# A change to a kernel

A Trainium2 kernel in raw Bass. Each change is traced through the code before it is run; then its result is given, and at the end why.

## The inputs

From the reference program:

~~~python
kernel_name = 'mk_gnn_ffn_d1_gnn_r8_b538a9'
_drawn_inputs = setup_inputs
def setup_inputs(seed: int=0):
    np.random.seed(seed)
    _w = jnp.asarray
    def _rec_inputs():
        import jax
        import jax.numpy as jnp
        _gk = jax.random.key(seed)
        x = -6.415e-05 + 1 * jax.random.normal(jax.random.fold_in(_gk, 1), (2500, 512), jnp.float32)
        src = jax.random.randint(jax.random.fold_in(_gk, 2), (80000,), 0, 2500, jnp.int32)
        dst = jax.random.randint(jax.random.fold_in(_gk, 3), (80000,), 0, 2500, jnp.int32)
        _o = jnp.argsort(dst, stable=True)
        src = src[_o]
        dst = dst[_o]
        return (x, src, dst)
    x, src, dst = _rec_inputs()
    def _L0_gnn_setup():
        import jax, jax.numpy as jnp
        import numpy as np
        N_NODES = 2500
        key = jax.random.key(seed)
        ks = jax.random.split(key, 6)
        d = 512
        E = 80000
        x = jax.random.normal(ks[0], (N_NODES, d), dtype=jnp.float32)
        edge_index = jax.random.randint(ks[1], (2, E), 0, N_NODES, dtype=jnp.int64)
        s = 1.0 / np.sqrt(d)
        W1 = jax.random.uniform(ks[2], (d, d), jnp.float32, -s, s)
        b1 = jax.random.uniform(ks[3], (d,), jnp.float32, -s, s)
        W2 = jax.random.uniform(ks[4], (d, d), jnp.float32, -s, s)
        b2 = jax.random.uniform(ks[5], (d,), jnp.float32, -s, s)
        return {'x': x, 'edge_index': edge_index, 'W1': W1, 'b1': b1, 'W2': W2, 'b2': b2}
    _L0_gnn_all = _L0_gnn_setup()
    _L0_gnn_in = {k: v for k, v in _L0_gnn_all.items() if k in ('W1', 'b1', 'W2', 'b2')}
    del _L0_gnn_all
    def _L0_ffn_setup():
        import jax, jax.numpy as jnp
        import numpy as np
        B, L, D, H, E, K = (8, 1024, 512, 256, 8, 2)
        SCALE = 0.02
        key = jax.random.key(seed)
        ks = jax.random.split(key, 6)
        return {'x': jax.random.normal(ks[0], (B, L, D), dtype=jnp.float32), 'Wg': jax.random.normal(ks[1], (D, E), dtype=jnp.float32) * SCALE, 'W1': jax.random.normal(ks[2], (E, D, H), dtype=jnp.float32) * SCALE, 'b1': jax.random.normal(ks[3], (E, H), dtype=jnp.float32) * SCALE, 'W2': jax.random.normal(ks[4], (E, H, D), dtype=jnp.float32) * SCALE, 'b2': jax.random.normal(ks[5], (E, D), dtype=jnp.float32) * SCALE}
    _L0_ffn_all = _L0_ffn_setup()
    _L0_ffn_in = {k: v for k, v in _L0_ffn_all.items() if k in ('Wg', 'W1', 'b1', 'W2', 'b2')}
    del _L0_ffn_all
    return {'x': x, 'src': src, 'dst': dst, 'L0_gnn_W1': _L0_gnn_in['W1'], 'L0_gnn_b1': _L0_gnn_in['b1'], 'L0_gnn_W2': _L0_gnn_in['W2'], 'L0_gnn_b2': _L0_gnn_in['b2'], 'L0_ffn_Wg': _L0_ffn_in['Wg'], 'L0_ffn_W1': _L0_ffn_in['W1'], 'L0_ffn_b1': _L0_ffn_in['b1'], 'L0_ffn_W2': _L0_ffn_in['W2'], 'L0_ffn_b2': _L0_ffn_in['b2']}
def setup_inputs(seed=0):
    import zlib
    import numpy as np
    out = dict(_drawn_inputs(seed))
    spreads = {}
    factors = {'L0_gnn_b1': 8.0, 'L0_gnn_b2': 3.601, 'L0_ffn_b1': 36.336, 'L0_ffn_b2': 6.562}
    for name, (base, spread) in spreads.items():
        noise = np.random.default_rng([zlib.crc32(name.encode()), seed]).standard_normal(out[name].shape)
        drawn = base * np.exp(spread * noise) if base else spread * noise
        out[name] = jnp.asarray(drawn.astype(out[name].dtype))
    for name, factor in factors.items():
        out[name] = (out[name] * factor).astype(out[name].dtype)
    return out
~~~

## The kernel

This version passes the check below. Parts that the changes do not touch are left out, as marked.

~~~python
from contextlib import ExitStack
import concourse.bass as bass
from concourse import mybir
F32 = mybir.dt.float32
F32R = mybir.dt.float32r
F16 = mybir.dt.float16
BF16 = mybir.dt.bfloat16
I32 = mybir.dt.int32
U32 = mybir.dt.uint32
ALU = mybir.AluOpType
ACT = mybir.ActivationFunctionType
AX = mybir.AxisListType
N, D, E = 2500, 512, 80000
P = 125
T = N // P
KC = D // 128
# ... lines 17 to 19 left out
W = 20
NW = N // W
MW = W * T
HW = W // 2
MH = MW // 2
KS = 4
# ... lines 26 to 28 left out
G = 5
GN = N // G
# ... lines 31 to 35 left out
RING = 4
NE, H, HC = 8, 256, 2
B = 256
# ... lines 39 to 41 left out
NT = 2 * (NB + 1)
# ... lines 43 to 49 left out
def gnn_moe(nc, x, src, dst, gW1, gb1, gW2, gb2, Wg, eW1, eb1, eW2, eb2, out):
    ctx = ExitStack()
    with ctx:
        def sem(name):
            return ctx.enter_context(nc.semaphore(name))
        def allocator(stack):
            return lambda name, shape, dt: stack.enter_context(nc.sbuf_tensor(name, shape, dt))
        edge_rows = nc.dram_tensor("edge_rows", [ROWS, 2 * CH], F32).ap()
        spans_d = nc.dram_tensor("spans_d", [2, NCH], F32).ap()
        xt_d = nc.dram_tensor("xt_d", [N, D], F32).ap()
# ... lines 60 to 63 left out
        ident = keep("ident", [128, 128], F32)
# ... lines 65 to 68 left out
        Wg_sb = keep("Wg_sb", [128, KC, NE], F32)
        logits = keep("logits", [P, T, NE], F32)
# ... lines 71 to 73 left out
        sb = allocator(graph)
# ... lines 75 to 84 left out
        general.close()
        counts = sb("counts", [128, 2, T, GN], BF16)
        gather = ExitStack()
# ... lines 88 to 93 stand in the diff
        b1_col = sb("b1_col", [128, KC], F32)
        b2_row = sb("b2_row", [P, D], F32)
        key_w = sb("key_w", [128, NW, SL, 2], F16)
# ... lines 97 to 103 left out
        sb = allocator(early)
# ... lines 105 to 131 left out
        sb = allocator(late)
        hT_hi = sb("hT_hi", [128, KC, GN], F32R)
        hT_lo = sb("hT_lo", [128, KC, GN], F32R)
# ... lines 135 to 142 stand in the diff
        graph.close()
        ffn = ExitStack()
        sb = allocator(ffn)
# ... lines 146 to 179 left out
        sb = allocator(route)
        before = sb("before", [P, P], F16)
# ... lines 182 to 204 left out
        sb = allocator(work)
# ... lines 206 to 217 left out
        psum = ctx.enter_context(nc.psum_tensor("psum", [128, 8, 512], F32))
        WIN, AGG, SM = 0, 2, 6
        names = (
            "dst_in src_in next_blank next_in x_in_a x_in_b x_in_c x_in_d w1_in w2_in small_in tables spans_ready keys_ready "
            "spans_out spans_in rows_out idx_ready gathered rows_turned rows_used stats_ready std_ready xn_ready xn_hi_ready "
# ... lines 223 to 229 stand in the diff
            "ew_in_a ew_in_b w_hi_ready w_lo_ready eb_in b2_in_a b2_in_b xg_in_a xg_in_b xg_in_c x_now_ready turned xT_hi_ready xT_ready up_done "
            "gelu_ready he_ready down_done y0_taken y1_taken y_scaled waits_known rows_free y_out_a y_out_b").split()
        S = {n: sem(n) for n in names}
# ... lines 233 to 240 stand in the diff
        b2_in = [S["b2_in_a"], S["b2_in_b"]]
        def stepper(eng, s):
            count = [0]
            def step(ins):
                ins.then_inc(s, 1)
                count[0] += 1
                eng.wait_ge(s, count[0])
# ... lines 248 to 253 left out
        def _(sp):
            for cut in CUTS:
                sp.dma_start(dst_i[cut], dst.rearrange("(p e) -> p e", p=P)[cut]).then_inc(S["dst_in"], 16)
            for cut in CUTS:
                sp.dma_start(src_i[cut], src.rearrange("(p e) -> p e", p=P)[cut]).then_inc(S["src_in"], 16)
# ... lines 259 to 265 left out
            for t in range(T):
                if t == 4:
# ... lines 268 to 272 left out
                    for cut in CUTS:
                        sp.dma_start(edge_rows[0:NCH, :].rearrange("(p c) e -> p (c e)", p=P)[cut],
                                     edge_rows_sb[cut].rearrange("p c a e -> p (c a e)")).then_inc(S["rows_out"], 16)
                    sp.wait_ge(S["spans_out"], 16)
                    sp.dma_start(spans_b[:], spans_d.rearrange("(o a) c -> o a c", o=1).broadcast_to([NW, 2, NCH])).then_inc(S["spans_in"], 16)
                if t >= 4:
                    sp.wait_ge(S["xn_ready"], t - 3)
                for cut in CUTS:
                    sp.dma_start(x_in[cut, t % 4], x_tiles[cut, t]).then_inc(x_in_sems[t % 4], 16)
            sp.wait_ge(S["range_ready"], 2)
            sp.dma_start(range_d[:, 2 * NW:], flag_i[:]).then_inc(S["range_out"], 16)
            sp.wait_ge(S["range_out"], 16)
            sp.dma_start(range_row[:, 2 * NW:], range_d[:, 2 * NW:]).then_inc(S["range_in"], 16)
            sp.wait_ge(S["range_in"], 16)
            flag = sp.value_load(range_row[0:1, 2 * NW:], min_val=0, max_val=1)
            with sp.If(flag > 0):
                sp.wait_ge(S["bounds_ready"], 1)
                sp.dma_start(range_d[0, 0:2 * NW].rearrange("(w a) -> w a", a=2), span_i[:]).then_inc(S["bounds_out"], 16)
                sp.wait_ge(S["bounds_out"], 16)
                sp.dma_start(range_row[:, 0:2 * NW], range_d[:, 0:2 * NW]).then_inc(S["bounds_in"], 16)
# ... lines 293 to 300 left out
            def store(g, tiles):
                for q in tiles:
                    n = 4 * g + q
# ... lines 304 to 311 stand in the diff
                if e >= 2:
                    sp.wait_ge(S["w_hi_ready"], e - 1)
                    sp.wait_ge(S["w_lo_ready"], e - 1)
                sp.dma_start(w_raw[:, e % 2, 0].rearrange("p (k h) -> p k h", k=KC),
                             eW1[e].rearrange("(k p) h -> p k h", p=128)).then_inc(ew_in[e % 2], 16)
# ... lines 317 to 334 stand in the diff
                if it < G:
                    sp.wait_ge(S["counts_ready"], WG * (it + 1))
                    with sp.If(flag > 0):
# ... lines 338 to 345 stand in the diff
            sp.dma_start(eb1_col[:], eb1.rearrange("e (k p) -> p (e k)", p=128), allow_slow_non_contiguous=True).then_inc(S["eb_in"], 16)
            load_expert(3)
            load_expert(4)
            def load_bias(k):
# ... lines 350 to 353 left out
                sp.dma_start(b2_now[:, k % 2], eb2[bass.ds(expert, 1), :].broadcast_to([128, D])).then_inc(b2_in[k % 2], 16)
# ... lines 355 to 379 left out
        def _(pool):
# ... lines 381 to 402 left out
            cols = self_cols[:].rearrange("p (w h) -> p w h", w=W)
# ... lines 404 to 408 left out
            pool.iota(win_base[:], pattern=[[MH, 2], [MW, NW]], base=0, channel_multiplier=0, **small).then_inc(S["tables"], 1)
# ... lines 410 to 425 left out
            def split_low(e):
                pool.wait_ge(ew_in[e % 2], 32 * (e // 2 + 1))
                pool.wait_ge(S["w_hi_ready"], e + 1)
                pool.tensor_tensor(w1_lo[e][:], w_raw[:, e % 2, 0].rearrange("p (k h) -> p k h", k=KC), w1_hi[e][:].bitcast(F32), ALU.subtract)
                pool.tensor_tensor(w2_lo[e][:], w_raw[:, e % 2, 1].rearrange("p (k h) -> p k h", k=HC), w2_hi[e][:].bitcast(F32), ALU.subtract)\
                    .then_inc(S["w_lo_ready"], 1)
            pool.wait_ge(S["small_in"], 48)
            for g in range(G):
                for m in range(KC):
                    pool.wait_ge(S["relu_ready"], 4 * g + m + 1)
                    if m == 0 and g >= 1:
                        pool.wait_ge(S["mlp2_done"], 4 * g)
# ... lines 438 to 451 stand in the diff
            pool.iota(iota_p[:], pattern=[[0, 1]], base=1, channel_multiplier=1, **small)
            pool.iota(lane[:].rearrange("p (k i) -> p k i", i=4), pattern=[[0, NT // 4], [128, 4]], base=N + 1, channel_multiplier=1, **small)
            pool.iota(landed_before[:].rearrange("p (k two) -> p k two", two=2), pattern=[[32, (NB + 1) // 2], [0, 2]], base=0,
# ... lines 455 to 461 left out
            pool.affine_select(out=goes_on[:], in_=goes_on[:], compare_op=ALU.is_gt, fill=0.0, base=0,
                               pattern=[[0, NE], [1, T]], channel_multiplier=0).then_inc(S["route_tables"], 1)
# ... lines 464 to 469 left out
            def add_rows(k):
                pool.wait_ge(S["rows_free"], k + 1)
                for i in range(2):
                    pool.wait_ge(S["y_scaled"], 2 * k + i + 1)
# ... lines 474 to 479 stand in the diff
            for k in range(NB):
                if k == 0:
# ... lines 482 to 486 left out
        def _(act):
            step = stepper(act, S["act_step"])
            for n, (raw, s) in enumerate(((gW1, S["w1_in"]), (gW2, S["w2_in"]))):
# ... lines 490 to 492 left out
                if n == 0:
                    act.dma_start(Wg_sb[:], Wg.rearrange("(k p) e -> p k e", p=128)).then_inc(S["small_in"], 16)
                    act.dma_start(b1_col[:], gb1.rearrange("(k p) -> p k", p=128), allow_slow_non_contiguous=True).then_inc(S["small_in"], 16)
                    act.dma_start(b2_row[:], gb2.rearrange("(o n) -> o n", o=1).broadcast_to([P, D])).then_inc(S["small_in"], 16)
                    act.wait_ge(S["tables"], 2)
                    for t in range(T):
                        act.wait_ge(S["stats_ready"], t + 1)
                        act.activation(std1[:, t:t + 1], mv1[:, t, 1:2], ACT.Sqrt, bias=eps_t[0:P, 0:1]).then_inc(S["std_ready"], 1)
                        if t >= 1:
                            act.wait_ge(S["xn_ready"], t)
                            act.activation(xn_hi[:, t - 1], xn[:, (t - 1) % 2], ACT.Copy).then_inc(S["xn_hi_ready"], 1)
                    act.wait_ge(S["xn_ready"], T)
# ... lines 505 to 553 stand in the diff
                            w = WG * it + WP * part + j
                            act.wait_ge(S["win_done"], w + 1)
                            if part == 0 and j == 0 and it >= 2:
                                act.wait_ge(S["agg_done"], it - 1)
                            place = W * (WP * part + j)
                            act.activation(counts[:, it % 2, :, place:place + W],
                                           psum[:, WIN + j % 2, 0:MW].rearrange("p (w h) -> p h w", w=W),
                                           ACT.Copy).then_inc(S["counts_ready"], 1)
                        if 0 <= it - 3 and (part, j) == (2, 2):
# ... lines 563 to 589 stand in the diff
                for i in range(2):
                    act.wait_ge(S["turned"], 2 * k + i + 1)
                    act.activation(xT_hi[:, :, i * 128:(i + 1) * 128], psum[:, i].rearrange("p (c n) -> p c n", c=KC), ACT.Copy)\
                       .then_inc(S["xT_hi_ready"], 1)
            def take_block(k):
                act.wait_ge(xg_in[k % XB], 32 * (k // XB + 1))
                if k >= 1:
                    act.wait_ge(S["turned"], 2 * k)
                act.activation(x_now[:], xg[:, k % XB], ACT.Copy).then_inc(S["x_now_ready"], 1)
# ... lines 599 to 622 left out
        def _(dve):
# ... lines 624 to 639 left out
            def normalise_end(t):
# ... lines 641 to 644 left out
                ins = dve.tensor_scalar(xn[:, t % 2], x_in[:, t % 4], mv1[:, t, 0:1], rstd1[:, t:t + 1],
                                        ALU.subtract, ALU.mult)
                ins.then_inc(S["xn_ready"], 1)
            def find_windows():
# ... lines 649 to 653 left out
                for a in range(2):
                    ins = dve.tensor_scalar(slot_i[:, a], slot_iota[:], first[:, a:a + 1], None, ALU.add)
# ... lines 656 to 689 left out
            with dve.If(flag > 0):
# ... lines 691 to 728 left out
                dve.wait_ge(S["gen_stored"], NW + 1)
            def one_hots(w):
                if w >= RING:
                    dve.wait_ge(S["win_done"], w - RING + 1)
                for hot, iota, value, width in ((hot_key, iota_key, key_w, MH), (hot_lo, iota_lo, lo_w, 128)):
                    shape = [128, SL, width // 2, 2]
                    ins = dve.tensor_tensor(hot[:, w % RING].rearrange("p s (n two) -> p s n two", two=2),
# ... lines 736 to 738 left out
                ins.then_inc(S["hot_ready"], 1)
            def split_sums(g):
                if g == 0:
                    dve.wait_ge(S["w_split"], 2)
                for c in range(KC):
                    dve.wait_ge(S["hT_hi_ready"], 4 * g + c + 1)
                    dve.tensor_tensor(hT_lo[:, c], psum[:, AGG + c, 0:GN], hT_hi[:, c].bitcast(F32), ALU.subtract)\
# ... lines 746 to 757 stand in the diff
                dve.wait_ge(S["std2_ready"], n + 1)
# ... lines 759 to 771 stand in the diff
                    dve.max(top[:, n], logits[:, n]).then_inc(S["top_ready"], 1)
                for q in tiles:
# ... lines 774 to 780 stand in the diff
                        if it < G:
                            one_hots(WG * it + WP * part + j)
                        if 0 <= it - 3 and (part, j) == (3, 3):
                            gate_take(it - 3, (0, 1))
                        if 0 <= it - 3 and (part, j) == (4, 2):
# ... lines 786 to 806 stand in the diff
            for c in range(2):
                ins = dve.tensor_tensor(chosen[:, c], experts, topf[:, c].rearrange("p (n o) -> p n o", o=1).broadcast_to([P, T, NE]),
                                        ALU.is_equal)
            step(ins)
            dve.tensor_tensor(either[:], chosen[:, 0], chosen[:, 1], ALU.add).then_inc(S["chosen_ready"], 1)
# ... lines 812 to 829 left out
            for c in range(2):
                ins = dve.tensor_tensor(picked[:, c], chosen[:, c], slot_of[:].rearrange("p e n -> p n e"), ALU.mult)
# ... lines 832 to 841 left out
            def pair_over(ap, rows, width):
                return ap.rearrange("p n (o two) -> p n o two", o=1).broadcast_to([P, rows, width // 2, 2])
            dve.tensor_copy(dest_tile16[:], twice(dest_tile[:]))
            step(dve.scalar_tensor_tensor(dest_row[:], twice(dest_tile[:]), -128.0, twice(dest[:]), ALU.mult, ALU.add))
# ... lines 846 to 851 stand in the diff
            for n in range(0, 2 * T, SPREAD):
                dve.tensor_tensor(pairs(at_row[:, n:n + SPREAD]), row_pairs(iota_128[:], SPREAD),
# ... lines 854 to 884 left out
            def turned_low(k):
                for i in range(2):
                    dve.wait_ge(S["xT_hi_ready"], 2 * k + i + 1)
                    part = slice(i * 128, (i + 1) * 128)
# ... lines 889 to 923 left out
        def _(pe):
            mm = pe.matmul
# ... lines 926 to 936 left out
            with pe.If(flag > 0):
                pe.wait_ge(S["rows_used"], SL)
                for n, (v, j) in enumerate((v, j) for v in range(2) for j in range(CPP)):
                    ins = pe.transpose(psum[:, AGG + n // 4, 128 * (n % 4):128 * (n % 4) + P], edge_rows_sb[:, j, v], ident[0:P, 0:P])
# ... lines 941 to 944 left out
                bank = psum[:, WIN, 0:MW]
                pe.wait_ge(S["bounds_in"], 16)
                with pe.Fori(0, NW) as w:
# ... lines 948 to 951 left out
                    with pe.Fori(start, end) as c:
                        n = pe.snap(visit, min_val=0, max_val=NW * NCH)
                        pe.wait_ge(S["gen_ready"], n + 1)
                        mm(bank, gen_lo[:], gen_key[:], start=False, stop=False).then_inc(S["gen_free"], 1)
# ... lines 956 to 958 left out
            def window(w, j):
                free = {0: w, 1: w - 1}.get(j, w - 1)
                if free > 0:
                    pe.wait_ge(S["counts_ready"], free)
# ... lines 963 to 969 left out
            def sums(g, part):
# ... lines 971 to 974 left out
                for t in range(TP * part, TP * part + TP):
# ... lines 976 to 978 left out
                    for n, half in enumerate((xn_hi, xn_lo)):
                        for c in range(KC):
                            ins = mm(psum[:, AGG + c, 0:GN], half[:, t, c * 128:(c + 1) * 128], counts[0:P, g % 2, t],
                                     start=(t == 0 and n == 0), stop=(t == T - 1 and n == 1))
                if part == PARTS - 1:
                    ins.then_inc(S["agg_main"], 1)
                    with pe.If(flag > 0):
                        pe.wait_ge(S["rest_in"], 16 * (g + 1))
                        for t in range(T):
                            for half in (xn_hi, xn_lo):
                                for c in range(KC):
                                    mm(psum[:, AGG + c, 0:GN], half[:, t, c * 128:(c + 1) * 128], counts[0:P, g % 2, t],
                                       start=False, stop=(t == T - 1 and half is xn_lo), skip_group_check=True)
# ... lines 992 to 1001 stand in the diff
                cols = slice(m * 128, (m + 1) * 128)
# ... lines 1003 to 1024 stand in the diff
                for q in tiles:
                    n = 4 * g + q
# ... lines 1027 to 1036 stand in the diff
            def gate(g, tiles):
                for q in tiles:
                    n = 4 * g + q
                    pe.wait_ge(S["xt_T_ready"], n + 1)
                    for c in range(KC):
# ... lines 1042 to 1049 stand in the diff
                            window(WG * it + WP * part + j, j)
                        if 0 <= it - 3:
                            if (part, j) == (2, 2):
                                gate_turn(it - 3, (0, 1))
                            if (part, j) == (3, 0):
# ... lines 1055 to 1069 stand in the diff
            mm(psum[0:P, 0, 0:T * NE], before[:], choices, start=True, stop=True)
            mm(psum[0:P, 1, 0:T * NE], ones16[:], choices, start=True, stop=True).then_inc(S["ranked"], 1)
            pe.wait_ge(S["parts_ready"], 2)
            for n in range(2 * T):
                if n % SPREAD == 0:
                    pe.wait_ge(S["spread_ready"], n // SPREAD + 1)
                ins = mm(psum[:, 2, 0:2 * NT], at_row[:, n], token_part[:, n].rearrange("p a s -> p (a s)"),
                         start=(n == 0), stop=(n == 2 * T - 1))
            ins.then_inc(S["spread_done"], 1)
            def turn(k):
                pe.wait_ge(S["x_now_ready"], k + 1)
                for i in range(2):
                    for c in range(KC):
                        ins = pe.transpose(psum[:, i, c * 128:(c + 1) * 128], x_now[:, i, c * 128:(c + 1) * 128], ident[:])
                    ins.then_inc(S["turned"], 1)
            pe.wait_ge(S["score_parts"], 2)
            for n in range(2 * T):
                ins = mm(psum[:, 6, 0:2 * NT], at_row[:, n], token_part[:, n].rearrange("p a s -> p (a s)"),
                         start=(n == 0), stop=(n == 2 * T - 1))
            ins.then_inc(S["score_spread"], 1)
# ... lines 1090 to 1093 left out
            for e in range(NE):
                end = pe.value_load(end_i[0:1, e:e + 1], min_val=1, max_val=NB)
                pe.wait_ge(S["w_lo_ready"], e + 1)
                with pe.Fori(start, end) as k:
                    pe.wait_ge(S["xT_ready"], k * 2 + 2)
                    trio = [(w1_hi, xT_hi), (w1_lo, xT_hi), (w1_hi, xT_lo)]
                    for m in range(HC):
                        cols = slice(m * 128, (m + 1) * 128)
                        for c in range(KC):
                            for i, (w_, x_) in enumerate(trio):
                                ins = mm(psum[:, 2 + m, 0:B], w_[e][:, c, cols], x_[:, c], start=(c == 0 and i == 0),
# ... lines 1105 to 1108 left out
                    for m in range(HC):
                        pe.wait_ge(S["he_ready"], k * 2 + (m + 1))
                        for i in range(2):
                            if m == 0:
                                pe.wait_ge((S["y0_taken"], S["y1_taken"])[i], k + 1)
                            for n, (h_, w_) in enumerate(trio):
                                ins = mm(psum[:, 4 + i, :], h_[:, m, i * 128:(i + 1) * 128], w_[e][:, m],
# ... lines 1116 to 1124 left out
                    pe.sem_inc(S["turned"], 2)
# ... lines 1126 to 1145 left out
~~~

## The check

Each version is built for the chip and then run in the instruction-level simulator with its race detector on. The run must end, and the outputs must be finite and agree with the reference within bounds. A version can fail by a data race, a semaphore race, a deadlock, NaN or inf, wrong values, a read of memory that it has not written, or a refusal by the build. The simulator fills memory that was never written with NaN and refuses most reads of bytes that still belong to an earlier tile. The race detector takes semaphore waits and drains, with what follows from them, as order. Queue order serves between TensorE's matmuls and transposes, except in the row-tile case below; on another engine it does not order a compute instruction's write after an earlier compute instruction's read, whatever the distance. It also counts as data races, when nothing orders them, two engines on one PSUM bank and 32-partition quadrant, reads included; two matmuls from different row tiles of one tiling mode into one bank and quadrant; and two Pool instructions in which different Q7 cores both read or both write the same 16 partitions, the cores being counted from each operand's start partition. A wait on an engine's compute instruction covers its earlier compute instructions. Most reads of SBUF or PSUM bytes last written under another tensor's name are refused, padding included.

## Change 1, to the kernel above

~~~diff
--- before.py
+++ after.py
@@ -88,6 +88,9 @@
         slot_rows = allocator(gather)("slot_rows", [NW, SL, 2 * CH], F32)
         dst_next = allocator(gather)("dst_next", [P, 2, CPP * CH], I32)
         gather.close()
+        turned = ExitStack()
+        gate_x = allocator(turned)("gate_x", [128, 4, KC * P], F32)
+        turned.close()
         hot_key = sb("hot_key", [128, RING, SL, MH], F16)
         hot_lo = sb("hot_lo", [128, RING, SL, 128], F16)
         W1_hi, W1_lo, W2_hi, W2_lo = (sb(n, [128, KC, D], F32R) for n in ("W1_hi", "W1_lo", "W2_hi", "W2_lo"))
@@ -135,8 +138,8 @@
         h1 = sb("h1", [128, 2, GN], F32)
         h1_hi = sb("h1_hi", [128, KC, GN], F32R)
         h1_lo = sb("h1_lo", [128, KC, GN], F32R)
-        x_res = sb("x_res", [P, 2, D], F32)
-        x2 = sb("x2", [P, 2, D], F32)
+        x_res = sb("x_res", [P, 4, D], F32)
+        x2 = sb("x2", [P, 4, D], F32)
         xt = sb("xt", [P, 4, D], F32)
         ln2 = sb("ln2", [P, 2, 10], F32)
         late.close()
@@ -223,7 +226,7 @@
             "xn_lo_ready w_split flaws_ready flaws_done range_ready range_out range_in bounds_step bounds_ready bounds_out bounds_in "
             "gen_cleared gen_turned gen_taken gen_free gen_ready gen_win gen_half gen_split gen_stored gen_saved counts_in rest_in "
             "hot_ready win_done counts_ready counts_final agg_main agg_done hT_hi_ready hT_ready mlp1_done relu_ready h1_split "
-            "mlp2_done x2_ready std2_ready xt_ready res_in_a res_in_b res_sum x2_out_a x2_out_b xt_turned xt_T_ready gate_done "
+            "mlp2_done x2_ready std2_ready xt_ready res_in_a res_in_b res_in_c res_in_d res_sum x2_out_a x2_out_b x2_out_c x2_out_d xt_turned xt_T_ready gate_done "
             "gate_taken top_ready topi_ready dve_step act_step pool_step "
             "spare_out x2_landed route_tables chosen_ready ranked slots_known at_tile_ready parts_ready spread_ready spread_done tokens_ready "
             "shifted_ready exp_ready score_parts score_spread targets_ready "
@@ -233,8 +236,8 @@
         block = ctx.enter_context(nc.Block())
         x_tiles = x.rearrange("(p t) d -> p t d", t=T)
         x_in_sems = [S["x_in_a"], S["x_in_b"], S["x_in_c"], S["x_in_d"]]
-        res_in = [S["res_in_a"], S["res_in_b"]]
-        x2_out = [S["x2_out_a"], S["x2_out_b"]]
+        res_in = [S["res_in_" + c] for c in "abcd"]
+        x2_out = [S["x2_out_" + c] for c in "abcd"]
         ew_in = [S["ew_in_a"], S["ew_in_b"]]
         xg_in = [S["xg_in_" + c] for c in "abc"]
         y_out = [S["y_out_a"], S["y_out_b"]]
@@ -304,8 +307,8 @@
                     rows = slice(n * P, (n + 1) * P)
                     sp.wait_ge(S["xt_ready"], n + 1)
                     for cut in CUTS:
-                        sp.dma_start(out[rows, :][cut], x2[cut, q % 2]).then_inc(x2_out[q % 2], 16)
-                        sp.dma_start(xt_d[rows, :][cut], xt[cut, q]).then_inc(x2_out[q % 2], 16)
+                        sp.dma_start(out[rows, :][cut], x2[cut, q]).then_inc(x2_out[q], 16)
+                        sp.dma_start(xt_d[rows, :][cut], xt[cut, q]).then_inc(x2_out[q], 16)
             def group_counts(n, g):
                 return counts[:, g % 2], counts_d[n, :, :, g * GN:(g + 1) * GN]
             def load_expert(e):
@@ -317,18 +320,12 @@
                 sp.dma_start(w_raw[:, e % 2, 1].rearrange("p (k h) -> p k h", k=HC),
                              eW2[e].rearrange("(k p) h -> p k h", p=128)).then_inc(ew_in[e % 2], 16)
             sp.dma_start(out[N:N + PAD, :], x[0:PAD, :]).then_inc(S["spare_out"], 16)
-            for it in range(G + 3):
+            for it in range(G + 1):
                 if 0 <= it - 3:
                     store(it - 3, (2, 3))
-                if it == G + 1:
-                    sp.wait_ge(S["agg_done"], G)
-                    load_expert(0)
-                    load_expert(1)
-                if 0 <= it - 2 < G:
+                if 0 <= it - 2:
                     store(it - 2, (0, 1))
-                if it == G + 1:
-                    load_expert(2)
-                if 0 <= it - 1 < G:
+                if 0 <= it - 1:
                     with sp.If(flag > 0):
                         sp.wait_ge(S["agg_main"], it)
                         sp.dma_start(*group_counts(1, it - 1)).then_inc(S["rest_in"], 16)
@@ -338,8 +335,14 @@
                         sp.dma_start(*group_counts(0, it)).then_inc(S["counts_in"], 16)
                         sp.wait_ge(S["counts_in"], 16 * (it + 1))
                     sp.sem_inc(S["counts_final"], 1)
-            for b in range(2):
-                sp.wait_ge(x2_out[b], 64 * 2 * G)
+            sp.wait_ge(S["agg_done"], G)
+            load_expert(0)
+            load_expert(1)
+            store(G - 2, (2, 3))
+            store(G - 1, range(4))
+            load_expert(2)
+            for q in range(4):
+                sp.wait_ge(x2_out[q], 64 * G)
             sp.wait_ge(S["spare_out"], 16)
             sp.sem_inc(S["x2_landed"], 1)
             sp.wait_ge(S["gate_done"], T)
@@ -438,14 +441,11 @@
                     pool.tensor_tensor(h1_lo[:, m], h1[:, m % 2], h1_hi[:, m].bitcast(F32), ALU.subtract)\
                         .then_inc(S["h1_split"], 1)
                 for q in range(4):
-                    pool.wait_ge(res_in[q % 2], 32 * (2 * g + q // 2 + 1))
-                    pool.tensor_tensor(x_res[:, q % 2], x_res[:, q % 2], b2_row[:], ALU.add).then_inc(S["res_sum"], 1)
-                    if g == G - 1 and q == 1:
-                        split_low(0)
-            for e in range(1, 3):
+                    pool.wait_ge(res_in[q], 32 * (g + 1))
+                    pool.tensor_tensor(x_res[:, q], x_res[:, q], b2_row[:], ALU.add).then_inc(S["res_sum"], 1)
+            for e in range(2):
                 split_low(e)
-            pool.wait_ge(S["x2_landed"], 1)
-            pool.wait_ge(S["gate_done"], T)
+            pool.wait_ge(S["mlp1_done"], 4 * G)
             pool.iota(iota_128[:], pattern=[[1, 128]], base=0, channel_multiplier=0, **small)
             pool.iota(iota_nt[:], pattern=[[1, NT]], base=0, channel_multiplier=0, **small)
             pool.iota(iota_n[:], pattern=[[0, 2], [1, T], [0, 2]], base=0, channel_multiplier=0, **small)
@@ -474,6 +474,8 @@
                     pool.indirect_dma_start(out=out[:, :], in_=y[:, k % 2, i], in_offset=None,
                                             out_offset=bass.IndirectOffsetOnAxis(ap=target_i[:, 2 * k + i:2 * k + i + 1], axis=0),
                                             compute_op=ALU.add).then_inc(y_out[k % 2], 16)
+            split_low(2)
+            pool.wait_ge(S["x2_landed"], 1)
             pool.wait_ge(S["tokens_ready"], 1)
             for k in range(XB):
                 gather(k)
@@ -505,49 +507,61 @@
                     act.activation(xn_hi[:, T - 1], xn[:, (T - 1) % 2], ACT.Copy).then_inc(S["xn_hi_ready"], 1)
             act.wait_ge(S["small_in"], 48)
             def load_residual(g, q):
-                n = 4 * g + q
-                if n >= 2:
-                    act.wait_ge(S["x2_ready"], n - 1)
+                if g >= 1:
+                    act.wait_ge(S["x2_ready"], 4 * (g - 1) + q + 1)
                 for cut in CUTS:
-                    act.dma_start(x_res[cut, q % 2], x[n * P:(n + 1) * P, :][cut]).then_inc(res_in[q % 2], 16)
+                    act.dma_start(x_res[cut, q], x[(4 * g + q) * P:(4 * g + q + 1) * P, :][cut]).then_inc(res_in[q], 16)
             def std2s(g, tiles):
                 for q in tiles:
                     act.wait_ge(S["x2_ready"], 4 * g + q + 1)
                     act.activation(ln2[:, q % 2, 8:9], ln2[:, q % 2, 7:8], ACT.Sqrt, bias=eps_t[0:P, 0:1])\
                        .then_inc(S["std2_ready"], 1)
-                    if q < 2:
-                        load_residual(g, q + 2)
             def gate_rows(g, tiles):
                 for q in tiles:
                     n = 4 * g + q
                     act.wait_ge(S["xt_turned"], n + 1)
-                    if q == 0 and g + 1 < G:
+                    if q == 0:
                         act.wait_ge(S["h1_split"], 4 * (g + 2))
                     if q >= 2:
                         act.wait_ge(S["gate_done"], n - 1)
                     act.activation(h1[:, q % 2], psum[:, SM + q % 2, 0:KC * P], ACT.Copy).then_inc(S["xt_T_ready"], 1)
+            def last_gate_rows(g, q):
+                n = 4 * g + q
+                act.wait_ge(S["xt_turned"], n + 1)
+                if g == G - 1:
+                    act.wait_ge(S["gate_done"], n - 3)
+                act.activation(gate_x[:, q], psum[:, WIN + q % 2, 0:KC * P], ACT.Copy).then_inc(S["xt_T_ready"], 1)
             def split_high(e):
                 act.wait_ge(ew_in[e % 2], 32 * (e // 2 + 1))
                 act.activation(w1_hi[e][:], w_raw[:, e % 2, 0].rearrange("p (k h) -> p k h", k=KC), ACT.Copy)
                 act.activation(w2_hi[e][:], w_raw[:, e % 2, 1].rearrange("p (k h) -> p k h", k=HC), ACT.Copy).then_inc(S["w_hi_ready"], 1)
-            for it in range(G + 3):
+            def sums_high(g):
+                act.wait_ge(S["agg_done"], g + 1)
+                for c in range(KC):
+                    if c == 0 and g >= 1:
+                        act.wait_ge(S["mlp1_done"], 4 * g)
+                    act.activation(hT_hi[:, c], psum[:, AGG + c, 0:GN], ACT.Copy).then_inc(S["hT_hi_ready"], 1)
+            def relu(g, m, bank):
+                act.wait_ge(S["mlp1_done"], 4 * g + m + 1)
+                if 4 * g + m >= 2:
+                    act.wait_ge(S["h1_split"], 4 * g + m - 1)
+                if m < 2 and g >= 2:
+                    act.wait_ge(S["gate_done"], 4 * (g - 1))
+                if m == 0 and g >= 1:
+                    act.wait_ge(S["mlp2_done"], 4 * g)
+                for half in (h1[:, m % 2], h1_hi[:, m]):
+                    ins = act.activation(half, psum[:, bank, 0:GN], ACT.Relu, bias=b1_col[:, m:m + 1])
+                ins.then_inc(S["relu_ready"], 1)
+            for it in range(G + 1):
                 g = it - 2
                 for part in range(PARTS):
-                    if 0 <= g < G and part == 0:
+                    if 0 <= g and part == 0:
                         if g == 0:
                             act.wait_ge(S["w_split"], 2)
-                        act.wait_ge(S["agg_done"], g + 1)
-                        for c in range(KC):
-                            if c == 0 and g >= 1:
-                                act.wait_ge(S["mlp1_done"], 4 * g)
-                            act.activation(hT_hi[:, c], psum[:, AGG + c, 0:GN], ACT.Copy).then_inc(S["hT_hi_ready"], 1)
-                    if part == 0 and 0 <= g - 1 < G:
+                        sums_high(g)
+                    if part == 0 and 0 <= g - 1:
                         std2s(g - 1, (2, 3))
-                        if g == G:
-                            split_high(2)
-                    if g == G - 1 and part in (2, 3):
-                        split_high(part - 2)
-                    if part == 4 and 0 <= g < G:
+                    if part == 4 and 0 <= g:
                         std2s(g, (0, 1))
                     for j in range(WP):
                         if it < G:
@@ -563,27 +577,36 @@
                             gate_rows(it - 3, (0, 1))
                         if 0 <= it - 3 and (part, j) == (3, 0):
                             gate_rows(it - 3, (2, 3))
-                    if 0 <= g < G:
+                    if 0 <= g:
                         for m in mlp1_chunks(part):
-                            act.wait_ge(S["mlp1_done"], 4 * g + m + 1)
-                            if 4 * g + m >= 2:
-                                act.wait_ge(S["h1_split"], 4 * g + m - 1)
-                            if m < 2 and g >= 2:
-                                act.wait_ge(S["gate_done"], 4 * (g - 1))
-                            if m == 0 and g >= 1:
-                                act.wait_ge(S["mlp2_done"], 4 * g)
-                            for half in (h1[:, m % 2], h1_hi[:, m]):
-                                ins = act.activation(half, psum[:, SM + m % 2, 0:GN], ACT.Relu, bias=b1_col[:, m:m + 1])
-                            ins.then_inc(S["relu_ready"], 1)
+                            relu(g, m, SM + m % 2)
                         if part == 2:
-                            load_residual(g, 0)
-                            load_residual(g, 1)
-            act.wait_ge(S["x2_landed"], 1)
-            split_high(3)
+                            for q in range(4):
+                                load_residual(g, q)
+            sums_high(G - 1)
+            std2s(G - 2, (2, 3))
+            for q in range(4):
+                load_residual(G - 1, q)
+            for m in range(4):
+                relu(G - 1, m, (WIN, WIN + 1, SM, SM + 1)[m])
+            for q in range(4):
+                last_gate_rows(G - 2, q)
+            split_high(0)
+            std2s(G - 1, (0,))
+            split_high(1)
+            std2s(G - 1, (1, 2))
+            last_gate_rows(G - 1, 0)
+            std2s(G - 1, (3,))
+            for q in range(1, 4):
+                last_gate_rows(G - 1, q)
+            split_high(2)
             act.wait_ge(S["shifted_ready"], 1)
             act.activation(shifted[:], shifted[:], ACT.Exp)
             act.activation(share[:], share[:], ACT.Exp).then_inc(S["exp_ready"], 1)
+            act.wait_ge(S["gate_done"], T)
+            split_high(3)
             split_high(4)
+            act.wait_ge(S["x2_landed"], 1)
             act.wait_ge(S["at_tile_ready"], 1)
             act.activation(token_part[:, :, 0], at_tile[:], ACT.Copy, scale=iota_p[:]).then_inc(S["parts_ready"], 1)
             def turned_high(k):
@@ -746,12 +769,13 @@
                        .then_inc(S["hT_ready"], 1)
             def residual(g, q):
                 n = 4 * g + q
+                bank = AGG + q if g == G - 1 else SM + q % 2
                 dve.wait_ge(S["mlp2_done"], n + 1)
                 dve.wait_ge(S["res_sum"], n + 1)
-                if n >= 2:
-                    dve.wait_ge(x2_out[q % 2], 64 * (2 * g + q // 2))
-                step(dve.tensor_tensor(x2[:, q % 2], psum[0:P, SM + q % 2, :], x_res[:, q % 2], ALU.add))
-                step(dve.bn_stats(ln2[:, q % 2, 0:6], x2[:, q % 2]))
+                if g >= 1:
+                    dve.wait_ge(x2_out[q], 64 * g)
+                step(dve.tensor_tensor(x2[:, q], psum[0:P, bank, :], x_res[:, q], ALU.add))
+                step(dve.bn_stats(ln2[:, q % 2, 0:6], x2[:, q]))
                 dve.bn_aggr(ln2[:, q % 2, 6:8], ln2[:, q % 2, 0:6]).then_inc(S["x2_ready"], 1)
             def residual_end(g, q):
                 n = 4 * g + q
@@ -759,13 +783,14 @@
                 if g >= 1:
                     dve.wait_ge(S["xt_turned"], n - 3)
                 step(dve.reciprocal(ln2[:, q % 2, 9:10], ln2[:, q % 2, 8:9]))
-                dve.tensor_scalar(xt[:, q], x2[:, q % 2], ln2[:, q % 2, 6:7], ln2[:, q % 2, 9:10],
+                dve.tensor_scalar(xt[:, q], x2[:, q], ln2[:, q % 2, 6:7], ln2[:, q % 2, 9:10],
                                   ALU.subtract, ALU.mult).then_inc(S["xt_ready"], 1)
             def gate_take(g, tiles):
+                base = WIN if g >= G - 2 else SM
                 for q in tiles:
                     n = 4 * g + q
                     dve.wait_ge(S["gate_done"], n + 1)
-                    dve.tensor_copy(logits[:, n], psum[0:P, SM + q % 2, 0:NE]).then_inc(S["gate_taken"], 1)
+                    dve.tensor_copy(logits[:, n], psum[0:P, base + q % 2, 0:NE]).then_inc(S["gate_taken"], 1)
                 for q in tiles:
                     n = 4 * g + q
                     dve.wait_ge(S["gate_taken"], n + 1)
@@ -774,7 +799,7 @@
                     n = 4 * g + q
                     dve.wait_ge(S["top_ready"], n + 1)
                     dve.max_index(topi[:, n], top[:, n], logits[:, n]).then_inc(S["topi_ready"], 1)
-            for it in range(G + 3):
+            for it in range(G + 1):
                 g = it - 2
                 for part in range(PARTS):
                     for j in range(WP):
@@ -786,21 +811,32 @@
                             gate_take(it - 3, (2, 3))
                         if j == RING - 1:
                             if part == 0:
-                                if 0 <= g < G:
+                                if 0 <= g:
                                     split_sums(g)
-                                if 0 <= g - 1 < G:
+                                if 0 <= g - 1:
                                     for q in (2, 3):
                                         residual(g - 1, q)
                                     for q in (2, 3):
                                         residual_end(g - 1, q)
-                            elif 0 <= g < G and part == 4:
+                            elif 0 <= g and part == 4:
                                 for q in (0, 1):
                                     residual(g, q)
                                 for q in (0, 1):
                                     residual_end(g, q)
+            split_sums(G - 1)
+            for q in (2, 3):
+                residual(G - 2, q)
+            for q in (2, 3):
+                residual_end(G - 2, q)
+            for q in range(4):
+                gate_take(G - 2, (q,))
+            for q in range(4):
+                residual(G - 1, q)
+                residual_end(G - 1, q)
+            for q in range(4):
+                gate_take(G - 1, (q,))
             def over(ap, shape):
                 return ap.broadcast_to(shape)
-            dve.wait_ge(S["x2_landed"], 1)
             dve.wait_ge(S["topi_ready"], T)
             step(dve.tensor_copy(topf[:], topi[:, :, 0:2].rearrange("p n c -> p c n")))
             experts = iota_e[:].rearrange("p (o e) -> p o e", o=1).broadcast_to([P, T, NE])
@@ -846,6 +882,7 @@
             dve.tensor_tensor(pairs(at_tile[:]), row_pairs(iota_nt[:], 2 * T), pair_over(dest_tile16[:], 2 * T, NT),
                               ALU.is_equal).then_inc(S["at_tile_ready"], 1)
             dve.wait_ge(S["at_tile_ready"], 1)
+            dve.wait_ge(S["x2_landed"], 1)
             dve.tensor_tensor(pairs(token_part[:, :, 1]), pairs(at_tile[:]),
                               pair_over(iota_n[:].rearrange("p c n two -> p (c n) two"), 2 * T, NT), ALU.mult)\
                .then_inc(S["parts_ready"], 1)
@@ -992,10 +1029,16 @@
                     mm(psum[0:127, AGG + KC - 1, 0:MW], self_row[:, 128:255], self_cols[:], start=False, stop=True,
                        skip_group_check=True).then_inc(S["agg_done"], 1)
             def mlp1(g, m):
+                bank = (WIN, WIN + 1, SM, SM + 1)[m] if g == G - 1 else SM + m % 2
                 if m == 0:
                     pe.wait_ge(S["hT_ready"], 4 * (g + 1))
                     pe.wait_ge(S["w_split"], 1)
-                if m >= 2:
+                if g == G - 1:
+                    if m == 0:
+                        pe.wait_ge(S["counts_ready"], NW)
+                    if m >= 2:
+                        pe.wait_ge(S["x2_ready"], 4 * g + m - 1)
+                elif m >= 2:
                     pe.wait_ge(S["relu_ready"], 4 * g + m - 1)
                 elif g >= 1:
                     pe.wait_ge(S["x2_ready"], 4 * g + m - 1)
@@ -1003,22 +1046,24 @@
                 trio = [(W1_hi, hT_hi), (W1_lo, hT_hi), (W1_hi, hT_lo)]
                 for k in range(KC):
                     for n, (w_, h_) in enumerate(trio):
-                        ins = mm(psum[:, SM + m % 2, 0:GN], w_[:, k, cols], h_[:, k], start=(k == 0 and n == 0),
+                        ins = mm(psum[:, bank, 0:GN], w_[:, k, cols], h_[:, k], start=(k == 0 and n == 0),
                                  stop=(k == KC - 1 and n == 2))
                 ins.then_inc(S["mlp1_done"], 1)
             def mlp2(g, q):
+                bank = AGG + q if g == G - 1 else SM + q % 2
                 if q == 0:
                     pe.wait_ge(S["h1_split"], 4 * (g + 1))
                     pe.wait_ge(S["w_split"], 2)
-                if q >= 2:
-                    pe.wait_ge(S["x2_ready"], 4 * g + q - 1)
-                elif g >= 1:
-                    pe.wait_ge(S["gate_taken"], 4 * (g - 1) + q + 3)
+                if g < G - 1:
+                    if q >= 2:
+                        pe.wait_ge(S["x2_ready"], 4 * g + q - 1)
+                    elif g >= 1:
+                        pe.wait_ge(S["gate_taken"], 4 * (g - 1) + q + 3)
                 rows = slice(q * P, (q + 1) * P)
                 trio = [(h1_hi, W2_hi), (h1_hi, W2_lo), (h1_lo, W2_hi)]
                 for k in range(KC):
                     for n, (h_, w_) in enumerate(trio):
-                        ins = mm(psum[0:P, SM + q % 2, :], h_[:, k, rows], w_[:, k], start=(k == 0 and n == 0),
+                        ins = mm(psum[0:P, bank, :], h_[:, k, rows], w_[:, k], start=(k == 0 and n == 0),
                                  stop=(k == KC - 1 and n == 2))
                 ins.then_inc(S["mlp2_done"], 1)
             def gate_turn(g, tiles):
@@ -1027,10 +1072,8 @@
                     pe.wait_ge(S["xt_ready"], n + 1)
                     if q >= 2:
                         pe.wait_ge(S["gate_taken"], n - 1)
-                    elif g + 1 < G:
+                    else:
                         pe.wait_ge(S["relu_ready"], 4 * (g + 1) + q + 3)
-                    elif g + 1 == G:
-                        pe.wait_ge(S["x2_ready"], 4 * G)
                     for c in range(KC):
                         ins = pe.transpose(psum[:, SM + q % 2, c * P:(c + 1) * P], xt[:, q, c * 128:(c + 1) * 128], ident[0:P, 0:P])
                     ins.then_inc(S["xt_turned"], 1)
@@ -1042,8 +1085,25 @@
                         ins = mm(psum[0:P, SM + q % 2, 0:NE], h1[:, q % 2, c * P:(c + 1) * P], Wg_sb[:, c],
                                  start=(c == 0), stop=(c == KC - 1))
                     ins.then_inc(S["gate_done"], 1)
+            def last_gate_turn(g, q):
+                n = 4 * g + q
+                pe.wait_ge(S["xt_ready"], n + 1)
+                if g == G - 2 and q < 2:
+                    pe.wait_ge(S["relu_ready"], 4 * (G - 1) + q + 1)
+                else:
+                    pe.wait_ge(S["gate_taken"], n - 1)
+                for c in range(KC):
+                    ins = pe.transpose(psum[:, WIN + q % 2, c * P:(c + 1) * P], xt[:, q, c * 128:(c + 1) * 128], ident[0:P, 0:P])
+                ins.then_inc(S["xt_turned"], 1)
+            def last_gate(g, q):
+                n = 4 * g + q
+                pe.wait_ge(S["xt_T_ready"], n + 1)
+                for c in range(KC):
+                    ins = mm(psum[0:P, WIN + q % 2, 0:NE], gate_x[:, q, c * P:(c + 1) * P], Wg_sb[:, c],
+                             start=(c == 0), stop=(c == KC - 1))
+                ins.then_inc(S["gate_done"], 1)
             pe.wait_ge(S["small_in"], 48)
-            for it in range(G + 3):
+            for it in range(G + 1):
                 for part in range(PARTS):
                     for j in range(WP):
                         if it < G:
@@ -1055,15 +1115,30 @@
                                 gate_turn(it - 3, (2, 3))
                             if (part, j) == (3, 3):
                                 gate(it - 3, (2, 3))
-                    if 0 <= it - 1 < G:
+                    if 0 <= it - 1:
                         sums(it - 1, part)
-                    if 0 <= it - 2 < G:
+                    if 0 <= it - 2:
                         for m in mlp1_chunks(part):
                             mlp1(it - 2, m)
                         for q in mlp2_tiles(part):
                             mlp2(it - 2, q)
                     if 0 <= it - 3 and part == 2:
                         gate(it - 3, (0, 1))
+            for m in range(4):
+                mlp1(G - 1, m)
+            for q in (0, 2):
+                last_gate_turn(G - 2, q)
+                last_gate_turn(G - 2, q + 1)
+                last_gate(G - 2, q)
+                last_gate(G - 2, q + 1)
+            for q in range(3):
+                mlp2(G - 1, q)
+            last_gate_turn(G - 1, 0)
+            mlp2(G - 1, 3)
+            last_gate(G - 1, 0)
+            for q in range(1, 4):
+                last_gate_turn(G - 1, q)
+                last_gate(G - 1, q)
             pe.wait_ge(S["chosen_ready"], 1)
             pe.wait_ge(S["route_tables"], 1)
             choices = either[:].rearrange("p n e -> p (n e)")
~~~

### Trace

1. The hunks, in order.
- A `turned` stack holds `gate_x` [128,4,500] F32 and closes, so `hot_key` reuses its bytes.
- `x_res` and `x2` grow from 2 to 4 slots, 4096 bytes more per partition each.
- Semaphores `res_in_c/d` and `x2_out_c/d` are new, and both lists now hold four.
- SP: `store` indexes by `q`; the loop shrinks to `G + 1` trips; a tail stores groups G-2 and G-1 and loads experts 0 to 2.
- Pool: residual slots by `q`; `split_low` moves; the route tables wait for `mlp1_done` 4G; `x2_landed` moves later.
- ACT: `sums_high` and `relu` become helpers; `last_gate_rows` writes `gate_x` from WIN banks; a tail follows the loop.
- DVE: `residual` takes its bank from AGG in the last group; `gate_take` reads WIN for the last two groups; a tail is added and the `x2_landed` wait moves.
- PE: `mlp1` of the last group uses banks WIN, WIN+1, SM, SM+1; `mlp2` uses AGG+q; `last_gate_turn`, `last_gate` and a tail are added.

2. Constants. G = 5, D = 512, T = 20, KC = 4, NW = 125, WIN = 0, AGG = 2, SM = 6. Tiles are n = 4g+q, from 0 to 19. The loop has trips it = 0..5, so inside it `mlp1`, `mlp2` and the part-4 residuals reach g = 3, and gates reach g = 2. Group 4's MLP, group 3's late residuals and the gates of groups 3 and 4 fall to the tails.

3. The four-slot residuals: do the counts agree? Old code ended on `x2_out[b]` at 64·2·G with two tiles per group on each semaphore, so one tile adds 64. Now slot q gets 64 per group; `dve.wait_ge(x2_out[q], 64 * g)` asks for every earlier store of the slot, and the end asks 64·5. `load_residual` waits `x2_ready` at 4(g-1)+q+1, the residual that last read the slot: for g = 1, q = 0 that is 1. Each `res_in[q]` gets 32 per group and Pool asks 32(g+1). A slot's next load follows Pool's read through `res_sum` and `x2_ready`. These counts agree.

4. Does trip it = 5 run out? ACT does `sums_high(3)`, `std2s(2,(2,3))` and `std2s(3,(0,1))`. DVE does `residual(2,2)`, `residual(2,3)` in part 0, then `residual(3,0)` and `residual(3,1)` in part 4. PE's `mlp1(3,0)` takes the branch `elif g >= 1`, waiting `x2_ready` at 4·3+0-1 = 11, i.e. tiles 0 to 10 done. Tile 10 is (2,2), the last user of bank SM. For m = 1 it is 12, tile (2,3), bank SM+1. So in this formula the subtracted 1 suits m = 0 and 1, paired with tiles 2 and 3 of the previous group. That trip's printed waits can be met.

5. PE's tail starts with
`for m in range(4): mlp1(G - 1, m)`.
m = 0 waits `hT_ready` 20 and `counts_ready` 125. DVE's `split_sums(4)` leads its tail and ACT's `sums_high(4)` leads ACT's; the latter waits `mlp1_done` 16, met by group 3. All 125 windows have been copied out of WIN, so banks 0 and 1 are free. m = 0 and m = 1 run and `mlp1_done` reaches 18.

6. m = 2 goes to bank SM. What does its wait ask? The line is
`if m >= 2: pe.wait_ge(S["x2_ready"], 4 * g + m - 1)`
under `g == G - 1`. With g = 4 and m = 2 the value is 16+2-1 = 17; with m = 3 it is 18. The previous users of SM and SM+1 are `mlp2(3,2)` and `mlp2(3,3)`, tiles 14 and 15, whose residuals bring `x2_ready` to 15 and 16. The wait therefore asks two more than freeing the bank needs. Who can supply count 17?

7. The printed increment of `x2_ready` is in `residual`: `dve.bn_aggr(...).then_inc(S["x2_ready"], 1)`, once per tile. The other waits count the same way: `std2s` asks 4g+q+1 for tile n, and the `mlp1(3,·)` values in step 4 fit. Count 17 is therefore `residual(4,0)`, tile 16. It first does `dve.wait_ge(S["mlp2_done"], n + 1)` with n = 16, so 17. `mlp2_done` is incremented by `mlp2`, and the 17th call is `mlp2(G - 1, 0)`. On PE that call stands after all four `mlp1(4,·)` and after the gates of group 3. PE cannot issue it while its own earlier instruction waits on the semaphore.

8. Could DVE arrive there some other way? Its tail does `split_sums(4)`, residuals 14 and 15, `residual_end`, then `gate_take(G - 2, (q,))`, which waits `gate_done` at 13. That comes from `last_gate(3,0)`, also behind the stuck `mlp1`. So DVE stops even before `residual(4,0)`, with `x2_ready` at 16. ACT's `relu(4,2)` waits `mlp1_done` 19 and stops. Pool gets through m = 0 and m = 1 of group 4, then stops at `relu_ready` 19. SP stops in `store(G - 1, ...)` at `xt_ready` 17. Every engine ends at a wait whose source lies behind PE's, on any schedule.

9. The remaining places. `gate_x` lies over the start of `hot_key`; ACT writes it after having waited `win_done` for all 125 windows, so PE's reads of the one-hots are over. The write `gate_x[:, q]` covers all 500 columns and 128 partitions, and `last_gate` reads only those, after `xt_T_ready`. WIN for `last_gate_turn(3,0)` waits `relu_ready` 17, its last reader. `mlp2(4,q)` on AGG+q waits `h1_split` 20, which follows group 4's `mlp1` and hence `hT_ready`, the last reads of AGG. These orders hold, though execution never gets that far.

10. The placement of the ffn and route tensors over the graph's bytes is in left-out lines, so whether the earlier `split_high`, the route tables' new `mlp1_done` 4G wait, or the extra 8192 bytes fit cannot be told. Operands are legal: `gate_x` is written by ScalarE from PSUM and read by TensorE from SBUF, and no Pool instruction gained a PSUM operand, which the Trainium skill's PSUM page forbids.

11. Weighing. The wait in `mlp1(G - 1, 2)` for `x2_ready` 17 is a cycle through PE itself: m = 2 needs `residual(4,0)`, which needs `mlp2(4,0)`, which follows m = 2 in PE's queue. It does not depend on timing or data. A space refusal or an overlay race remains unseen and only possible. The forecast is a deadlock in the tail of the graph phase.

Verdict before the run: it deadlocks (chance of passing: 2 in 100).

### Result

The version deadlocked.

~~~text
DeadlockException: Deadlock detected!
simulate(): machine quiescent with 58 timeline(s) still parked — deadlock:
  core 0 I-1289: parked on SemWait { wait: SyncWait { sync_type: semaphore, id: 157, ant_name: Some("relu_ready"), wait_mode: sem_ge_imm, wait_value: Some(19), wait_reg: None }, receive_overhead_ns: 35 }
  core 0 I-2340: parked on SemWait { wait: SyncWait { sync_type: semaphore, id: 156, ant_name: Some("mlp1_done"), wait_mode: sem_ge_imm, wait_value: Some(19), wait_reg: None }, receive_overhead_ns: 4 }
  core 0 I-331: parked on SemWait { wait: SyncWait { sync_type: semaphore, id: 162, ant_name: Some("xt_ready"), wait_mode: sem_ge_imm, wait_value: Some(17), wait_reg: None }, receive_overhead_ns: 0 }
  core 0 I-4480: parked on SemWait { wait: SyncWait { sync_type: semaphore, id: 174, ant_name: Some("gate_done"), wait_mode: sem_ge_imm, wait_value: Some(13), wait_reg: None }, receive_overhead_ns: 7 }
[cut]
~~~

## Trying a fix

Steps 6 and 7 found this fault: `mlp1(4,2)` waits for `x2_ready` 17 with 15 needed. Step 8's parked waits are the message's: ACT `mlp1_done` 19, Pool `relu_ready` 19, SP `xt_ready` 17, DVE `gate_done` 13. Tiles 14 and 15 free the banks at 15 and 16.

~~~diff
--- before.py
+++ after.py
@@ -1038,5 +1038,5 @@
                         pe.wait_ge(S["counts_ready"], NW)
                     if m >= 2:
-                        pe.wait_ge(S["x2_ready"], 4 * g + m - 1)
+                        pe.wait_ge(S["x2_ready"], 4 * g + m - 3)
                 elif m >= 2:
                     pe.wait_ge(S["relu_ready"], 4 * g + m - 1)
~~~

With g = 4 the waits become 15 and 16, which `residual(3,2)` and `residual(3,3)` supply before DVE needs anything from the tail's gates. They still cover the last reads of SM and SM+1. The later printed waits of all engines can be followed to `gate_done` 20. The risk is a hidden second fault: the ffn and route tensors laid over graph bytes in left-out lines, touched earlier now by ACT, Pool or DVE. Passing is more likely than not. Chance of passing: 72 in 100.

The patched version passed the check.

The run confirms that asking for 15 and 16 ends the deadlock and that no second fault appears in the check; on a chip the patched version was not run. It cures the fault: each wait still orders the last residual read of SM or SM+1 before the new write, and no part of the change is given up. The overlays that the forecast left open raised nothing. Their placement stands in left-out lines, so only the passing check speaks for them.

## Why change 1 failed

The rule that decides the case comes from the code: an engine's waits and instructions run in the order of its stream, so a wait never ends if the count it asks for depends, directly or through other engines, on an instruction behind it in that same stream. The Trainium skill's architecture page gives each engine its own program counter and joins engines only by semaphores.

Before the change `relu_ready` protected m >= 2, since the banks alternated within the group. A chip would hang as well (not run).

The trace in hindsight. The forecast was right. Steps 6 and 7 decided it, by setting the count asked for beside the one that frees the bank and by finding its supplier behind PE's own wait. The stops that step 8 predicted for ACT, Pool, SP and DVE match the message; PE's own parked wait is not among the lines printed before the cut. Step 10 left space and the overlay of later tensors open, since those lines are left out. The patched version changes this wait alone and passes, which settles both for the check.

To carry over. When a group's matmuls are moved to other PSUM banks, recompute each bank-free wait from that bank's new previous user. Then check that neither the instruction supplying the count nor anything it waits for stands behind the wait in the same engine's stream.
